# A change to a kernel

A Trainium2 kernel in raw Bass. Each change is traced through the code before it is run; then its result is given, and at the end why.

## The inputs

From the reference program:

~~~python
kernel_name = 'mk_perceiver_d1_seqx_r4_dd0b7d'
~~~

The reference program's inputs, by name, type and shape:

~~~text
x: float32 [16, 64, 256]
ctx_1024: float32 [16, 1601, 256]
L0_xattn_Wq: float32 [256, 512]
L0_xattn_Wk: float32 [256, 512]
L0_xattn_Wv: float32 [256, 512]
L0_xattn_Wo: float32 [512, 256]
L0_xattn_bo: float32 [256]
L0_attn_Wq: float32 [256, 256]
L0_attn_bq: float32 [256]
L0_attn_Wk: float32 [256, 256]
L0_attn_bk: float32 [256]
L0_attn_Wv: float32 [256, 256]
L0_attn_bv: float32 [256]
L0_attn_Wo: float32 [256, 256]
L0_attn_bo: float32 [256]
L0_ffn_w_gate: float32 [1024, 256]
L0_ffn_w_up: float32 [1024, 256]
L0_ffn_w_down: float32 [256, 1024]
~~~

## The kernel

This version passes the check below. Parts that the changes do not touch are left out, as marked.

~~~python
from contextlib import ExitStack
import concourse.bass as bass
from concourse import mybir
F32 = mybir.dt.float32
F32R = mybir.dt.float32r
BF16 = mybir.dt.bfloat16
ACT = mybir.ActivationFunctionType
ALU = mybir.AluOpType
AX = mybir.AxisListType
P = 128
BANK = 512
ROUND = 1.5 * 2.0 ** 23
MASKED = -1e30
def perceiver_layer(nc, a, out):
    NB, S, D = a["x"].shape
    M = a["ctx_nat"].shape[1]
    HID = a["xWq"].shape[1]
    DH = 64
    NH = HID // DH
    SCALE = DH ** -0.5
    KD = D // P
    NJ = NH // 2
# ... lines 23 to 30 left out
    ROWS = NB * S
    RT = ROWS // P
    EPS = 1e-5
    NG = len(GR)
    NS = NJ * NC
    AH, AD = 16, D // 16
    HO = P // AD
    F = a["w_gate"].shape[1]
    FT = F // P
    QMAX, QEPS = 127.0, 1e-5
    assert (KD, len(CH), NG, NQ, RT) == (2, NC, 4, BANK, 8) and NC == 4 and NB % 2 == 0
    x_rows = a["x"].rearrange("b s d -> (b s) d").rearrange("(r p) d -> p r d", p=P)
    out_rows = out.rearrange("b s d -> (b s) d").rearrange("(r p) d -> p r d", p=P)
    with ExitStack() as ctx:
        def sb(name, shape, dt=F32):
# ... lines 46 to 52 stand in the diff
        ident = sb("ident", [P, P])
        ident16 = sb("ident16", [P, P], BF16)
        xs = sb("xs", [P, RT, D])
        heads = sb("heads", [P, NJ, ROWS])
        wk_hi = sb("wk_hi", [P, NJ, D], F32R)
        wk_lo = sb("wk_lo", [P, NJ, D], F32R)
        wv_hi = sb("wv_hi", [P, KD, HID], F32R)
        wv_lo = sb("wv_lo", [P, KD, HID], F32R)
        raw_t = sb("raw_t", [P, 2, KD, BANK])
# ... lines 62 to 77 left out
        rinv = sb("rinv", [P, 2, NJ])
        stats = sb("stats", [P, RT, 6])
# ... lines 80 to 87 left out
        xnT, wq = (prob1[:, at:at + KD * n].rearrange("p (k r) -> p k r", k=KD)
                   for at, n in ((RT * D, ROWS), (RT * D + KD * ROWS, HID)))
        PW = 2 * P
        up8 = sb("up8", [P, KD * F], BF16)
        w_q8 = [heads[:, :, 0:PW].bitcast(BF16), up8[:, :].rearrange("p (n c) -> p n c", n=NJ),
                heads[:, :, PW:2 * PW].bitcast(BF16)]
        bias_qkv = sb("bias_qkv", [P, 3, KD])
        bias_q = sb("bias_q", [P, KD])
# ... lines 96 to 101 stand in the diff
        w_mean = sb("w_mean", [P, 3])
        w_scale = sb("w_scale", [P, 3])
        hid_k = sb("hid_k", [P, 3])
        prob0 = prob[:, 0, :, :].rearrange("p j m -> p (j m)")
        w_raw = [prob0[:, n * KD * F:(n + 1) * KD * F] for n in range(3)]
        sq_raw = raw_t[:, :, :, :].rearrange("p a k n -> p a (k n)")
        ct_hi_f = ct_hi[:, :, :].rearrange("p k m -> p (k m)")
        ct_lo_f = ct_lo[:, :, :].rearrange("p k m -> p (k m)")
        def parts_at(m, n):
            return tuple(f[:, m:m + n * D].rearrange("p (k d) -> p k d", k=n) for f in (ct_hi_f, ct_lo_f))
# ... lines 112 to 124 stand in the diff
        xn_f = both[:, :, at:at + D]
        relu = both[:, :, at:at + F]
# ... lines 127 to 134 stand in the diff
        def pair_parts(at, n, w):
            return tuple(f[:, at:at + n * w].rearrange("p (k r) -> p k r", k=n) for f in (cn_hi_f, cn_lo_f))
        h_in = pair_parts(0, NJ, PW)
# ... lines 138 to 151 stand in the diff
        mv_p = sb("mv_p", [P, 2, 2, 2])
        var_p = sb("var_p", [P, 2, 2])
        rstd_p = sb("rstd_p", [P, 2, 2])
        spare = sb("spare", [P, 4])
        (amax, aclip, ainv, ascale, a2, c_h, hmax, hraw, habs, hinv, hscale, out_k) = (
            sb(name, [P, 2]) for name in ("amax", "aclip", "ainv", "ascale", "a2", "c_h", "hmax", "hraw", "habs", "hinv",
                                          "hscale", "out_k"))
        wkT = prob[:, 0, 1, 0:NJ * D].rearrange("p (k n) -> p k n", k=NJ)
# ... lines 160 to 197 left out
        w_lo_ok = sem("w_lo_ok")
        ot_ok = sem("ot_ok")
        heads_ok = sem("heads_ok")
# ... lines 201 to 216 stand in the diff
        masks_ok = sem("masks_ok")
        causal_ok = sem("causal_ok")
        wabs_ok = sem("wabs_ok")
# ... lines 220 to 224 left out
        wround_ok = sem("wround_ok")
        wq8_ok = sem("wq8_ok")
        hidk_ok = sem("hidk_ok")
# ... lines 228 to 235 stand in the diff
        def starts(b):
            return isinstance(b, int) and b == 0
        NG_Q = 2 * KD
        FOLD_AT = 6
        pair_ps = [b[:, :].rearrange("p (j b r) -> p j b r", j=2, b=2) for b in misc_ps]
        block = ctx.enter_context(nc.Block())
# ... lines 242 to 248 left out
        def _(sp):
# ... lines 250 to 253 left out
            def load_n(b, g):
# ... lines 255 to 259 left out
                else:
                    sp.dma_start(raw_n[0:LAST, g % 2, 0, :], a["ctx_nat"][b, lo * P:M, :]).then_inc(ld_n[g % 2], 16)
# ... lines 262 to 327 left out
        def _(pool):
# ... lines 329 to 366 left out
            for h in range(2):
                here = slice(h * RT // 2, (h + 1) * RT // 2)
# ... lines 369 to 377 left out
            pool.affine_select(out=causal2[:, :, :], in_=causal2[:, :, :], compare_op=ALU.is_ge, fill=MASKED,
                               base=0, pattern=[[-S, 2], [-1, S]], channel_multiplier=1).then_inc(masks_ok, 1)
            pool.affine_select(out=own[:, :], in_=own[:, :], compare_op=ALU.is_ge, fill=0.0,
                               base=0, pattern=[[-AD, HO]], channel_multiplier=1).then_inc(masks_ok, 1)
            pool.wait_ge(masks_ok, 5)
            pool.affine_select(out=own[:, :], in_=own[:, :], compare_op=ALU.is_ge, fill=0.0,
                               base=AD - 1, pattern=[[AD, HO]], channel_multiplier=-1).then_inc(masks_ok, 1)
            pool.wait_ge(xn_ok, RT)
            pool.wait_ge(ld_w, 48)
            pool.tensor_tensor(xs[:, :, :], xs[:, :, :], bo_bc.unsqueeze(1).broadcast_to([P, RT, D]),
                               ALU.add).then_inc(bo_ok, 1)
# ... lines 389 to 396 left out
            def split_square(n, slot_):
                pool.wait_ge(sq_hi_ok, n + 1)
                pool.tensor_tensor(ct_lo_f[:, n * 4 * D:(n + 1) * 4 * D], sq_raw[:, slot_, :],
                                   ct_hi_f[:, n * 4 * D:(n + 1) * 4 * D].bitcast(F32), ALU.subtract
                                   ).then_inc(sq_lo_ok, 1)
            split_square(0, 0)
            split_n(NB - 1, 1)
            split_square(1, 1)
# ... lines 405 to 414 stand in the diff
            def rstd_of(n, stage, p):
                pool.wait_ge(T["var" + stage], p + 1)
                pool.tensor_tensor(rstd_p[:, n, :], var_p[:, n, :], nhalf[:, 0:2], ALU.pow).then_inc(T["rstd" + stage], 1)
            def keep_x(p):
                pool.tensor_copy(xs[:, bass.ds(p * 2, 2), :], x_f).then_inc(T["kept"], 1)
            def add_bias(p):
                pool.wait_ge(T["xn1"], p * 2 + 2)
                if not starts(p):
                    pool.wait_ge(T["xn2"], p * 2)
# ... lines 424 to 433 stand in the diff
                add_bias(i + 1)
            rstd_of(1, "2", RT // 2 - 1)
            keep_x(RT // 2 - 1)
        @block.scalar
        def _(act):
            def split_t(b, c, scored):
# ... lines 440 to 443 left out
                act.activation(ct_hi[:, :, lo:hi], raw_t[:, c % 2, :, 0:hi - lo], ACT.Copy).then_inc(t_hi_ok, 1)
            def split_n(b, g, read):
# ... lines 446 to 450 left out
                act.activation(cn_hi[0:n, lo:hi, :], raw_n[0:n, g % 2, 0:hi - lo, :], ACT.Copy).then_inc(n_hi_ok, 1)
            def exps(b, par, j):
                act.wait_ge(nmax_ok, b * 3 + max(j, 1))
                act.activation(prob[:, par, j, :], prob[:, par, j, :], ACT.Exp, bias=nmax[:, par, j:j + 1],
                               scale=1.0, accum_out=rsum[:, par, j:j + 1]).then_inc(exp_ok, 1)
            def split_qp(pair, g):
                m, k = g // KD, g % KD
                act.wait_ge(qp_ok, pair * NG_Q + (g + 1))
                act.activation(qp_hi[:, :, k, 2 * m * P:2 * (m + 1) * P].rearrange("p b (j r) -> p j b r", j=2),
                               pair_ps[g % 2], ACT.Copy).then_inc(qp_hi_ok, 1)
# ... lines 461 to 468 left out
            def heads_in(p):
                act.activation(h_in[0], heads[:, :, bass.ds(p * PW, PW)], ACT.Copy).then_inc(T["heads_hi"], 1)
# ... lines 471 to 543 left out
            def round_weights(n):
                act.wait_ge(wscale_ok, 1)
                act.activation(w_raw[n], w_raw[n], ACT.Copy, bias=ROUND, scale=w_scale[:, n:n + 1]).then_inc(wround_ok, 1)
            round_weights(0)
            split_acc(NB - 1, 1)
            round_weights(1)
# ... lines 550 to 590 stand in the diff
                    act.activation(hid[:, t, :], hid[:, t, :], ACT.Copy, bias=ROUND, scale=hscale[:, t:t + 1]
                                   ).then_inc(T["hround"], 1)
            def split_o(p):
                act.wait_ge(T["ot"], p + 1)
                for k in range(KD):
                    act.activation(oT[0][:, k, :], a_ps[1][:, k * PW:(k + 1) * PW], ACT.Identity,
                                   bias=bias_qkv[:, 2, k:k + 1], scale=1.0).then_inc(T["ot_hi"], 1)
# ... lines 598 to 610 stand in the diff
                    take_gate(pf)
                    square_gate(pf)
                if pa is not None:
                    exp_turn(pa)
                if pa is not None:
                    split_o(pa)
                if pf is not None:
                    round_hidden(pf)
                    take_hq(pf)
# ... lines 620 to 625 left out
        def _(dve):
            def take_scores(b, par, n):
# ... lines 628 to 630 left out
                dve.tensor_scalar(prob[:, par, j, lo:hi], score_ps[n % 2][:, 0:hi - lo], SCALE, None,
                                  ALU.mult, ALU.max, accum_out=cmax[:, par, j, c:c + 1]).then_inc(score_out, 1)
            def row_max(b, par, j):
                lo = 0 if j == 1 else j
                dve.wait_ge(score_out, b * NS + (j + 1) * NC)
                dve.tensor_reduce(nmax[:, par, lo:j + 1], cmax[:, par, lo:j + 1, :],
                                  AX.X, ALU.max, negate=True).then_inc(nmax_ok, 1)
# ... lines 638 to 648 left out
            def place_q(pair, m):
# ... lines 650 to 652 left out
                for h in range(2):
                    rows = slice(h * DH, (h + 1) * DH)
                    q = heads[rows, tiles_, bass.ds(pair * 2 * S, 2 * S)].rearrange("p j (b q) -> p j b q", b=2)
                    here = slice(h * S, (h + 1) * S)
# ... lines 657 to 673 left out
            def take_heads(pair):
                for m in range(2):
                    dve.wait_ge(ot_ok, pair * 2 + (m + 1))
                    for h in range(2):
                        rows = slice(h * DH, (h + 1) * DH)
# ... lines 679 to 682 left out
            def heads_in(p):
                src = heads[:, :, bass.ds(p * PW, PW)]
                dve.wait_ge(T["heads_hi"], p + 1)
                dve.tensor_tensor(h_in[1], src, h_in[0].bitcast(F32), ALU.subtract).then_inc(T["heads_lo"], 1)
# ... lines 687 to 755 left out
            dve.tensor_copy(ident16[:, :], ident[:, :]).then_inc(ident_ok, 1)
# ... lines 757 to 765 left out
            dve.wait_ge(q_out, 2 * NJ)
# ... lines 767 to 775 left out
            def weights_q(n):
                dve.wait_ge(wround_ok, n + 1)
                dve.tensor_scalar(w_q8[n], w_raw[n].rearrange("p (n c) -> p n c", n=NJ), ROUND - 1.0, ROUND, ALU.max, ALU.subtract).then_inc(wclip_ok, 1)
                dve.wait_ge(wclip_ok, n + 1)
                dve.tensor_scalar(w_q8[n], w_q8[n], 1.0, None, ALU.min).then_inc(wq8_ok, 1)
            def statistics(n, stage, p, x):
# ... lines 782 to 790 stand in the diff
            def normalise_rows(n, stage, p, x, xn_):
                dve.wait_ge(T["rstd" + stage], p + 1)
                for t in range(2):
                    dve.tensor_scalar(xn_[:, t, :], x[:, t, :], mv_p[:, n, t, 0:1], rstd_p[:, n, t:t + 1],
                                      ALU.subtract, ALU.mult).then_inc(T["xn" + stage], 1)
            def add_cross(p, banks=a_ps):
                if not starts(p):
                    dve.wait_ge(T["bias"], p)
                for t in range(2):
                    dve.wait_ge(T["y1"], p * 2 + (t + 1))
                    dve.tensor_tensor(x_a[:, t, :].unsqueeze(1), banks[2 * t][:, 0:D].unsqueeze(1),
                                      xs[:, bass.ds(p * 2 + t, 1), :], ALU.add).then_inc(T["x1"], 1)
            def split_x(p):
# ... lines 804 to 852 stand in the diff
                    dve.scalar_tensor_tensor(out=oT[1][:, k, :], in0=a_ps[1][:, k * PW:(k + 1) * PW],
                                             scalar=bias_qkv[:, 2, k:k + 1], in1=oT[0][:, k, :].bitcast(F32),
                                             op0=ALU.add, op1=ALU.subtract).then_inc(T["ot_lo"], 1)
            def add_attention(p):
                dve.wait_ge(T["bias"], p + 1)
                for t in range(2):
                    dve.wait_ge(T["y2"], p * 2 + (t + 1))
                    dve.tensor_tensor(x_f[:, t, :], a_ps[3 - 2 * t][:, 0:D], x_f[:, t, :], ALU.add).then_inc(T["x2"], 1)
# ... lines 861 to 867 stand in the diff
                    dve.wait_ge(T["xn2"], p * 2 + (t + 1))
                    dve.tensor_reduce(amax[:, t:t + 1], xn_f[:, t, :], AX.X, ALU.max, apply_absolute_value=True
# ... lines 870 to 873 left out
                dve.reciprocal(ainv[:, :], aclip[:, :]).then_inc(T["ainv"], 1)
                dve.wait_ge(T["ainv"], p + 1)
                dve.tensor_scalar(ascale[:, :], ainv[:, :], QMAX, None, ALU.mult).then_inc(T["ascale"], 1)
                dve.wait_ge(T["ascale"], p + 1)
# ... lines 878 to 886 stand in the diff
                dve.scalar_tensor_tensor(out=c_h[:, :], in0=a2[:, :], scalar=hid_k[:, 1:2], in1=aclip[:, :],
                                         op0=ALU.mult, op1=ALU.mult).then_inc(T["c"], 1)
            def hidden(p):
# ... lines 890 to 901 stand in the diff
                dve.wait_ge(T["hmax"], p * 2 + 2)
                dve.wait_ge(T["c"], p + 1)
                dve.tensor_tensor(hraw[:, :], hmax[:, :], c_h[:, :], ALU.mult).then_inc(T["hraw"], 1)
                dve.wait_ge(T["hraw"], p + 1)
                dve.tensor_scalar(habs[:, :], hraw[:, :], QEPS, None, ALU.max).then_inc(T["habs"], 1)
                dve.wait_ge(T["habs"], p + 1)
                dve.reciprocal(hinv[:, :], habs[:, :]).then_inc(T["hinv"], 1)
                dve.wait_ge(T["hinv"], p + 1)
# ... lines 910 to 919 stand in the diff
                for t in range(2):
                    dve.wait_ge(T["y3"], p * 2 + (t + 1))
                    dve.scalar_tensor_tensor(out=xs[:, bass.ds(p * 2 + t, 1), :], in0=f_ps[2 * t + 1][:, 0:D].unsqueeze(1),
                                             scalar=out_k[:, t:t + 1], in1=xs[:, bass.ds(p * 2 + t, 1), :],
                                             op0=ALU.mult, op1=ALU.add).then_inc(T["x3"], 1)
            def step(pa, pf):
# ... lines 926 to 940 stand in the diff
                if pf is None:
                    add_cross(pa + 1, f_ps)
                    statistics(0, "1", pa + 1, x_a)
                    normalise_rows(0, "1", pa + 1, x_a, xn_a)
                    dve.wait_ge(T["heads_lo"], 2)
                    weights_q(2)
                if pf is not None:
                    hidden(pf)
                if pa is not None:
                    take_outputs(pa)
                if pf is not None:
                    hidden_scales(pf)
# ... lines 953 to 959 stand in the diff
                        normalise_rows(0, "1", pa + 1, x_a, xn_a)
                if pf is None:
                    split_x(pa + 1)
                if pa is not None:
                    add_attention(pa)
                    statistics(1, "2", pa, x_f)
                    if pf is not None and not is_last(pa):
# ... lines 967 to 972 stand in the diff
            statistics(0, "1", 0, x_a)
            normalise_rows(0, "1", 0, x_a, xn_a)
# ... lines 975 to 977 left out
            dve.scalar_tensor_tensor(out=hid_k[:, 0:1], in0=w_mean[:, 0:1], scalar=QMAX ** -3, in1=w_mean[:, 0:1],
                                     op0=ALU.mult, op1=ALU.mult).then_inc(hidk_ok, 1)
            dve.wait_ge(hidk_ok, 1)
# ... lines 981 to 990 stand in the diff
                step(i + 1, i)
            step(RT // 2 - 1, RT // 2 - 2)
            step(None, RT // 2 - 1)
        @block.tensor
        def _(pe):
            def fold_q(pair, g):
                m, k = g // KD, g % KD
                if k == 0:
                    pe.wait_ge(qs_ok, pair * 4 + (2 * m + 2))
                if g >= 2:
                    pe.wait_ge(qp_lo_ok, pair * NG_Q + (g - 1))
                for j in (2 * m, 2 * m + 1):
                    for i, (w, q) in enumerate(((wk_hi, qs_hi), (wk_hi, qs_lo), (wk_lo, qs_hi))):
                        last = pe.matmul(pair_ps[g % 2][:, j % 2, :, :], w[:, j, k * P:(k + 1) * P], q[:, j, :, :],
                                         start=(j == 2 * m and i == 0), stop=(i == 2), skip_group_check=True)
                last.then_inc(qp_ok, 1)
            def scores(b, par, pair, n, first):
# ... lines 1008 to 1010 left out
                if n == 0:
                    pe.wait_ge(qp_lo_ok, pair * NG_Q + NG_Q)
# ... lines 1013 to 1018 left out
                for i, (q, c_t) in enumerate(parts):
                    for k in range(KD):
                        last = pe.matmul(o, q[:, par, k, j * P:(j + 1) * P], c_t[:, k, lo:lo + w],
                                         start=(i == 0 and k == 0), stop=(i == 2 and k == KD - 1))
                last.then_inc(score_ok, 1)
            def turn(b, par, t):
# ... lines 1025 to 1027 left out
                for j in range(NJ):
                    last = pe.transpose(turn_ps[s][0:n, j * P:(j + 1) * P], prob[:, par, j, t * P:t * P + n],
                                        ident[:, :])
                last.then_inc(turn_ok, 1)
            def pv(b, par, t):
# ... lines 1033 to 1037 left out
                for k in range(KD):
                    parts = ((cn_hi, pt_hi), (cn_hi, pt_lo), (cn_lo, pt_hi))
                    for i, (c_n, p_t) in enumerate(parts):
                        last = pe.matmul(acc_ps[par][k][:, :], c_n[0:n, t, k * P:(k + 1) * P], p_t[0:n, s, :],
                                         start=(t == 0 and i == 0), stop=(t == NT - 1 and i == 2),
                                         skip_group_check=True)
                last.then_inc(pv_ok, 1)
            def head_outputs(pair):
                pe.wait_ge(acc_lo_ok, pair * 2 * KD + 2 * KD)
                for j in range(NJ):
                    for i, (w, s) in enumerate(((wv_hi, acc_hi), (wv_hi, acc_lo), (wv_lo, acc_hi))):
                        for k in range(KD):
                            last = pe.matmul(pair_ps[j // 2][:, j % 2, :, :], w[:, k, j * P:(j + 1) * P],
# ... lines 1051 to 1082 left out
            def turn_rows(h):
                for r in range(h * RT // 2, (h + 1) * RT // 2):
# ... lines 1085 to 1087 left out
                    for k in range(KD):
                        last = pe.transpose(turn_ps[r % 2][:, k * P:(k + 1) * P], xn(r)[:, k * P:(k + 1) * P],
                                            ident[:, :])
                    last.then_inc(xt_ok, 1)
            def project_q(h, js):
                pe.wait_ge(xt_out, (h + 1) * RT // 2)
                for j in js:
                    if h == 0 and j >= 2 or j == 3:
                        pe.wait_ge(q_out, h * NJ + (j - 1))
                    for k in range(KD):
                        last = pe.matmul(q_bank(h, j)[:, :], wq[:, k, j * P:(j + 1) * P],
# ... lines 1099 to 1124 left out
            def project(o, moving, weights, nk, cols_):
                mh, ml = moving
                wh, wl = weights
                for i, (m, w) in enumerate(((mh, wh), (mh, wl), (ml, wh))):
                    for k in range(nk):
                        last = pe.matmul(o, m[:, k, cols_], w[:, k, :], start=(i == 0 and k == 0),
# ... lines 1131 to 1134 left out
            def cross_out(p, banks=a_ps):
                pe.wait_ge(T["heads_lo"], p + 1)
                for t in range(2):
                    project(banks[2 * t][:, 0:D], h_in, WO1, NJ, of_tile(t)).then_inc(T["y1"], 1)
            def turn_x(p):
                pe.wait_ge(T["xn1"], p * 2 + 2)
                for t in range(2):
                    for k in range(KD):
                        last = pe.transpose(a_ps[2][:, k * PW + t * P:k * PW + (t + 1) * P],
                                            xn_a[:, t, k * P:(k + 1) * P], ident[:, :])
                last.then_inc(T["xt"], 1)
            def qkv(p):
                pe.wait_ge(T["xt_lo"], p + 1)
                pe.wait_ge(sq_lo_ok, 3)
                for name, bank, (wh, wl) in (("k_ps", 0, AK), ("q_ps", 2, AQ)):
                    first = True
                    for o in range(KD):
                        for n, (w, x_t) in enumerate(((wh, xT[0]), (wh, xT[1]), (wl, xT[0]))):
                            for k in range(KD):
                                last = pe.matmul(a_ps[bank][:, o * PW:(o + 1) * PW], w[:, k, o * P:(o + 1) * P],
                                                 x_t[:, k, :], start=first, stop=(n == 2 and k == KD - 1),
                                                 skip_group_check=True)
                                first = False
                    last.then_inc(T[name], 1)
                if not starts(p):
                    pe.wait_ge(T["x2"], p * 2)
                for t in range(2):
# ... lines 1162 to 1215 stand in the diff
                                            o_sb[:, t, k * P:(k + 1) * P], ident[:, :])
                last.then_inc(T["ot"], 1)
            def attention_out(p):
                pe.wait_ge(T["ot_lo"], p * 2 + 2)
                for t in range(2):
# ... lines 1221 to 1230 stand in the diff
                    pe.wait_ge(T["ht_out"], p * 2 + (t + 1))
                    for g in range(FT):
                        last = pe.matmul(f_ps[2 * t + 1][:, 0:D], hqT[:, t, g * P:(g + 1) * P],
                                         w_q8[2][:, g // 2, g % 2 * D:(g % 2 + 1) * D], start=(g == 0), stop=(g == FT - 1))
                    last.then_inc(T["y3"], 1)
            def step(pa, pf):
                if pa is not None:
                    qkv(pa)
                if pf is not None:
                    turn_xq(pf)
                    inner(pf, 0, "gate")
                if pa is not None:
                    scores_a(pa)
                if pf is None:
# ... lines 1245 to 1312 left out
~~~

## The check

Each version is built for the chip and then run in the instruction-level simulator with its race detector on. The run must end, and the outputs must be finite and agree with the reference within bounds. A version can fail by a data race, a semaphore race, a deadlock, NaN or inf, wrong values, a read of memory that it has not written, or a refusal by the build. The simulator fills memory that was never written with NaN and refuses most reads of bytes that still belong to an earlier tile. The race detector takes semaphore waits and drains, with what follows from them, as order. Queue order serves between TensorE's matmuls and transposes, except in the row-tile case below; on another engine it does not order a compute instruction's write after an earlier compute instruction's read, whatever the distance. It also counts as data races, when nothing orders them, two engines on one PSUM bank and 32-partition quadrant, reads included; two matmuls from different row tiles of one tiling mode into one bank and quadrant; and two Pool instructions in which different Q7 cores both read or both write the same 16 partitions, the cores being counted from each operand's start partition. A wait on an engine's compute instruction covers its earlier compute instructions. Most reads of SBUF or PSUM bytes last written under another tensor's name are refused, padding included.

## Change 1, to the kernel above

~~~diff
--- before.py
+++ after.py
@@ -46,7 +46,8 @@
             return ctx.enter_context(nc.sbuf_tensor(name, shape, dt))
         def sem(name):
             return ctx.enter_context(nc.semaphore(name))
-        ps = [ctx.enter_context(nc.psum_tensor(f"bank{i}", [P, BANK], F32)) for i in range(8)]
+        halves = [ctx.enter_context(nc.psum_tensor(name, [P, 4, BANK], F32)) for name in ("low", "high")]
+        ps = [halves[i // 4][:, i % 4, :] for i in range(8)]
         score_ps, turn_ps = ps[0:2], ps[2:4]
         acc_ps = (ps[4:6], ps[6:8])
         misc_ps = ps[6:8]
@@ -96,6 +97,8 @@
         causal2 = sb("causal2", [P, 2, S])
         causal = sb("causal", [P, S], BF16)
         own = sb("own", [P, HO])
+        own2 = sb("own2", [P, 2])
+        bias_k2 = sb("bias_k2", [P, KD, 2])
         ones = sb("ones", [P, P])
         w_abs = sb("w_abs", [P, 3, 2])
         w_sum = sb("w_sum", [P, 3])
@@ -112,13 +115,14 @@
         WO1, (AQ, AK, AV, AO) = parts_at(0, NJ), (parts_at(NJ * D + i * KD * D, KD) for i in range(4))
         both = prob[:, :, :, :].rearrange("p t j m -> p t (j m)")
         x_a = both[:, :, 0:D]
-        q_sb = both[:, 0, D:D + KD * PW].rearrange("p (t o r) -> p t o r", t=2, o=KD)
-        k_sb = both[:, 1, D:D + KD * PW].rearrange("p (t o r) -> p t o r", t=2, o=KD)
-        at = D + KD * PW
-        k_blk = both[:, :, at:at + 4 * BANK].rearrange("p t (n h k) -> p t n h k", n=4, h=HO)
+        at = D
+        q_sb = both[:, :, at:at + KD * P].rearrange("p t (o r) -> p t o r", o=KD)
+        at += KD * P
+        k2 = both[:, :, at:at + 4 * P].rearrange("p t (o b j k) -> p t o b j k", o=KD, b=2, j=2)
+        at += 4 * P
         pT = both[:, :, at:at + AH * S].rearrange("p t (g r) -> p t g r", g=FT)
-        at += 4 * BANK
-        soft = both[:, :, at:at + AH * S].rearrange("p t (h k) -> p t h k", h=AH)
+        at += AH * S
+        soft = both[:, :, at:at + AH * S]
         at += AH * S
         x_f = both[:, :, at:at + D]
         at += D
@@ -127,8 +131,7 @@
         hid = both[:, :, at + F:at + 2 * F]
         at += 2 * F
         xn_a = both[:, :, at:at + D]
-        xq8 = both[:, :, at:at + D].bitcast(BF16)
-        xq, xqT = xq8[:, :, 0:D], xq8[:, :, D:2 * D]
+        xqT = both[:, :, at:at + D].bitcast(BF16)[:, :, 0:D]
         assert at + D <= NJ * M
         cn_hi_f = cn_hi[:, :, :].rearrange("p t d -> p (t d)")
         cn_lo_f = cn_lo[:, :, :].rearrange("p t d -> p (t d)")
@@ -138,14 +141,15 @@
         xT = pair_parts(NJ * PW, KD, PW)
         oT = pair_parts((NJ + KD) * PW, KD, PW)
         raw_n_f = raw_n[:, :, :, :].rearrange("p a t d -> p (a t d)")
-        VC = 4 * AD + 2
-        v_blk = raw_n_f[:, 0:2 * FT * VC].rearrange("p (t g c) -> p t g c", t=2, g=FT)
-        o_sb = raw_n_f[:, 2 * FT * VC:2 * FT * VC + 2 * D].rearrange("p (t d) -> p t d", t=2)
-        at = 2 * FT * VC + 2 * D
+        VC = 2 * AD + 2
+        VW = 4 * FT * VC
+        v_blk = raw_n_f[:, 0:VW].rearrange("p (t b g c) -> p t b g c", t=2, b=2, g=FT)
+        o_sb = raw_n_f[:, VW:VW + 2 * D].rearrange("p (t d) -> p t d", t=2)
+        at = VW + 2 * D
         bo2_bc = raw_n_f[:, at:at + D]
-        hq8 = sq_raw.bitcast(BF16)
-        hq, hqT = hq8[:, :, 0:F], hq8[:, :, F:2 * F]
+        hqT = sq_raw.bitcast(BF16)[:, :, 0:F]
         a_ps, f_ps = ps[0:4], ps[4:8]
+        a_all, f_all = halves
         nmax_a = sb("nmax_a", [P, 2, AH])
         rinv_a = sb("rinv_a", [P, 2, AH])
         stats_p = sb("stats_p", [P, 2, 2, 6])
@@ -201,16 +205,18 @@
         zero_q = sem("zero_q")
         T = {name: sem("t_" + name) for name in (
             "heads_hi", "heads_lo", "y1", "x1", "stats1", "mv1", "var1", "rstd1", "xn1", "xt", "xt_hi", "xt_lo",
-            "k_ps", "q_ps", "v_ps", "k_sb", "q_sb", "k_act", "k_dve", "v_sb", "score", "smax", "shifted", "exp",
+            "k_ps", "q_ps", "v_ps", "k2", "q_sb", "v_sb", "score", "smax", "shifted", "exp",
             "turned", "turned_out", "pv", "rinv", "o", "ot", "ot_hi", "ot_lo", "y2", "bias",
             "x2", "kept", "stats2", "mv2", "var2", "rstd2", "xn2", "amax", "aclip", "ainv", "ascale",
-            "xround", "xq", "xqt", "xqt_out", "gate", "up", "relu", "relu2", "hid", "hmax", "a2", "c", "hraw", "habs",
-            "hinv", "hscale", "out_k", "hround", "hq", "ht", "ht_out", "y3", "x3")}
+            "xround", "xqt", "xqt_out", "gate", "up", "relu", "relu2", "hid", "hmax", "a2", "c", "hraw", "habs",
+            "hinv", "hscale", "out_k", "hround", "ht", "ht_out", "y3", "x3")}
         ld_sq = [sem(f"ld_sq{n}") for n in range(3)]
         ld_f = [sem(f"ld_f{n}") for n in range(3)]
         ld_b = sem("ld_b")
         ld_bo2 = sem("ld_bo2")
         biasq_ok = sem("biasq_ok")
+        own2_ok = sem("own2_ok")
+        biask_ok = sem("biask_ok")
         sq_hi_ok = sem("sq_hi_ok")
         sq_lo_ok = sem("sq_lo_ok")
         zero_v = sem("zero_v")
@@ -228,8 +234,6 @@
         bo_ok = sem("bo_ok")
         def is_last(p):
             return isinstance(p, int) and p == RT // 2 - 1
-        ACT_HEADS = 5
-        keys = k_sb.rearrange("p t o (b s) -> p t (o b) s", b=2)
         PAIRS = NB // 2
         def q_bank(h, j):
             return score_ps[0] if h == 1 and j == 0 else misc_ps[j % 2]
@@ -405,10 +409,10 @@
             split_n(NB - 1, 2)
             split_n(NB - 1, 3)
             pool.wait_ge(n_lo_ok, NB * NG)
-            pool.memset(raw_n_f[:, 0:2 * FT * VC], 0.0).then_inc(zero_v, 1)
+            pool.memset(raw_n_f[:, 0:VW], 0.0).then_inc(zero_v, 1)
             pool.wait_ge(zero_v, 1)
             for h in range(2):
-                pool.memset(v_blk[h * S:(h + 1) * S, :, :, 4 * AD + h:4 * AD + h + 1], 1.0).then_inc(zero_v, 1)
+                pool.memset(v_blk[h * S:(h + 1) * S, :, :, :, 2 * AD + h:2 * AD + h + 1], 1.0).then_inc(zero_v, 1)
             pool.wait_ge(zero_v, 3)
             split_square(2, 0)
             pool.wait_ge(ld_bo2, 16)
@@ -424,10 +428,15 @@
                     pool.wait_ge(T["kept"], p)
                 pool.tensor_tensor(x_f, x_a, bo2_bc.unsqueeze(1).broadcast_to([P, 2, D]), ALU.add
                                    ).then_inc(T["bias"], 1)
+            def heads_in(p):
+                pool.wait_ge(T["heads_hi"], p + 1)
+                pool.tensor_tensor(h_in[1], heads[:, :, bass.ds(p * PW, PW)], h_in[0].bitcast(F32), ALU.subtract
+                                   ).then_inc(T["heads_lo"], 1)
             rstd_of(0, "1", 0)
             pool.wait_ge(wq8_ok, 2)
             add_bias(0)
             with pool.Fori(0, RT // 2 - 1) as i:
+                heads_in(i + 1)
                 rstd_of(0, "1", i + 1)
                 rstd_of(1, "2", i)
                 keep_x(i)
@@ -550,41 +559,49 @@
             act.wait_ge(ld_b, 48)
             act.activation(bias_q[:, :], bias_qkv[:, 0, :], ACT.Copy, scale=AD ** -0.5).then_inc(biasq_ok, 1)
             act.wait_ge(biasq_ok, 1)
+            act.wait_ge(biask_ok, KD)
+            act.wait_ge(zero_v, 3)
             def split_x(p):
                 act.wait_ge(T["xt"], p + 1)
                 act.activation(xT[0], a_ps[2][:, :].rearrange("p (k r) -> p k r", k=KD), ACT.Copy).then_inc(T["xt_hi"], 1)
             def take_qk(p):
-                for name, o_sb_, bank, bias, scale in (("k", k_sb, 0, bias_qkv[:, 1, :], 1.0),
-                                                       ("q", q_sb, 2, bias_q[:, :], AD ** -0.5)):
-                    act.wait_ge(T[name + "_ps"], p + 1)
-                    for o in range(KD):
-                        act.activation(o_sb_[:, :, o, :], a_ps[bank][:, o * PW:(o + 1) * PW].rearrange("p (t r) -> p t r", t=2),
-                                       ACT.Identity, bias=bias[:, o:o + 1], scale=scale).then_inc(T[name + "_sb"], 1)
-                    if name == "k":
-                        act.wait_ge(T["k_sb"], p * 2 + 2)
-                        for h in range(ACT_HEADS):
-                            act.activation(k_blk[:, :, :, h, :], keys, ACT.Copy, scale=own[:, h:h + 1]
-                                           ).then_inc(T["k_act"], 1)
+                act.wait_ge(T["k_ps"], p + 1)
+                for o in range(KD):
+                    for j in range(2):
+                        act.activation(k2[:, :, o, :, j, :],
+                                       a_ps[0][:, o * PW:(o + 1) * PW].rearrange("p (t b s) -> p t b s", t=2, b=2),
+                                       ACT.Identity, bias=bias_k2[:, o, j:j + 1], scale=own2[:, j:j + 1]
+                                       ).then_inc(T["k2"], 1)
+                act.wait_ge(T["q_ps"], p + 1)
+                for o in range(KD):
+                    act.activation(q_sb[:, :, o, :], a_ps[2][:, o * PW:(o + 1) * PW].rearrange("p (t r) -> p t r", t=2),
+                                   ACT.Identity, bias=bias_q[:, o:o + 1], scale=AD ** -0.5).then_inc(T["q_sb"], 1)
+            def take_v(p):
+                for t in range(2):
+                    act.wait_ge(T["v_ps"], p * 2 + (t + 1))
+                    for b in range(2):
+                        for h in range(2):
+                            act.activation(
+                                v_blk[h * S:(h + 1) * S, t, b, :, h * AD:(h + 1) * AD],
+                                a_ps[2 * t + 1][b * S:(b + 1) * S, 0:D].rearrange("p (g h d) -> p g h d", h=2, d=AD)[:, :, h, :],
+                                ACT.Copy).then_inc(T["v_sb"], 1)
             def take_gate(p):
                 for t in range(2):
                     act.wait_ge(T["gate"], p * 2 + (t + 1))
-                    for o in range(2):
-                        act.activation(relu[:, t, o * BANK:(o + 1) * BANK], f_ps[2 * t + o][:, :], ACT.Relu
-                                       ).then_inc(T["relu"], 1)
+                    act.activation(relu[:, t, :].rearrange("p (o n) -> p o n", o=2), f_all[:, 2 * t:2 * t + 2, :], ACT.Relu
+                                   ).then_inc(T["relu"], 1)
             def square_gate(p):
                 for t in range(2):
-                    act.wait_ge(T["relu"], p * 4 + (2 * t + 2))
+                    act.wait_ge(T["relu"], p * 2 + (t + 1))
                     act.activation(relu[:, t, :], relu[:, t, :], ACT.Square).then_inc(T["relu2"], 1)
             def exp_turn(p):
                 for t in range(2):
-                    act.wait_ge(T["shifted"], p * 4 + (2 * t + 2))
-                    act.activation(soft[:, t, :, :], soft[:, t, :, :], ACT.Exp).then_inc(T["exp"], 1)
+                    act.wait_ge(T["shifted"], p * 2 + (t + 1))
+                    act.activation(soft[:, t, :], soft[:, t, :], ACT.Exp).then_inc(T["exp"], 1)
                 for t in range(2):
                     act.wait_ge(T["turned"], p * 2 + (t + 1))
-                    for o in range(2):
-                        act.activation(pT[:, t, 4 * o:4 * o + 4, :],
-                                       a_ps[2 * t + o][:, :].rearrange("p (g r) -> p g r", g=4), ACT.Copy
-                                       ).then_inc(T["turned_out"], 1)
+                    act.activation(pT[:, t, :, :].rearrange("p (n g) r -> p n (g r)", n=2),
+                                   a_all[:, 2 * t:2 * t + 2, :], ACT.Copy).then_inc(T["turned_out"], 1)
             def round_hidden(p):
                 act.wait_ge(T["hscale"], p + 1)
                 for t in range(2):
@@ -598,13 +615,15 @@
             def take_hq(p):
                 for t in range(2):
                     act.wait_ge(T["ht"], p * 2 + (t + 1))
-                    act.activation(hqT[:, t, :], f_ps[2 * t][:, :].bitcast(BF16), ACT.Copy).then_inc(T["ht_out"], 1)
+                    act.activation(hqT[:, t, :].rearrange("p (o n) -> p o n", o=2), f_all[:, 2 * t:2 * t + 2, :],
+                                   ACT.Copy, bias=-ROUND).then_inc(T["ht_out"], 1)
             def step(pa, pf):
                 if pa is not None:
                     split_x(pa)
                     if pf is None:
                         round_weights(2)
                     take_qk(pa)
+                    take_v(pa)
                 if pa is not None and not is_last(pa):
                     heads_in(pa + 1)
                 if pf is not None:
@@ -782,9 +801,9 @@
                 for t in range(2):
                     dve.wait_ge(T["x" + stage], p * 2 + (t + 1))
                     dve.bn_stats(stats_p[:, n, t, :], x[:, t, :]).then_inc(T["stats" + stage], 1)
-                for t in range(2):
-                    dve.wait_ge(T["stats" + stage], p * 2 + (t + 1))
-                    dve.memset(spare[:, n * 2 + t:n * 2 + t + 1], 0.0)
+                dve.wait_ge(T["stats" + stage], p * 2 + 2)
+                dve.memset(spare[:, n:n + 1], 0.0)
+                for t in range(2):
                     dve.bn_aggr(mv_p[:, n, t, :], stats_p[:, n, t, :]).then_inc(T["mv" + stage], 1)
                 dve.wait_ge(T["mv" + stage], p * 2 + 2)
                 dve.tensor_scalar(var_p[:, n, :], mv_p[:, n, :, 1], EPS, None, ALU.add).then_inc(T["var" + stage], 1)
@@ -804,49 +823,28 @@
                 dve.wait_ge(T["xt_hi"], p + 1)
                 dve.tensor_tensor(xT[1], a_ps[2][:, :].rearrange("p (k r) -> p k r", k=KD), xT[0].bitcast(F32),
                                   ALU.subtract).then_inc(T["xt_lo"], 1)
-            def take_k(p):
-                dve.wait_ge(T["k_sb"], p * 2 + 2)
-                for h in range(ACT_HEADS, HO):
-                    dve.tensor_scalar(k_blk[:, :, :, h, :], keys, own[:, h:h + 1], None, ALU.mult).then_inc(T["k_dve"], 1)
-            def take_v(p):
-                for t in range(2):
-                    dve.wait_ge(T["v_ps"], p * 2 + (t + 1))
-                    for b in range(2):
-                        for h in range(2):
-                            dve.tensor_scalar(
-                                v_blk[h * S:(h + 1) * S, t, :, (2 * b + h) * AD:(2 * b + h + 1) * AD],
-                                a_ps[2 * t + 1][b * S:(b + 1) * S, 0:D].rearrange("p (g h d) -> p g h d", h=2, d=AD)[:, :, h, :],
-                                1.0, None, ALU.mult).then_inc(T["v_sb"], 1)
             def take_scores_a(p):
                 for t in range(2):
                     dve.wait_ge(T["score"], p * 2 + (t + 1))
-                    for o in range(2):
-                        dve.tensor_reduce(nmax_a[:, t, o * HO:(o + 1) * HO],
-                                          a_ps[2 * t + o][:, :].rearrange("p (h k) -> p h k", h=HO),
-                                          AX.X, ALU.max, negate=True).then_inc(T["smax"], 1)
-                    for o in range(2):
-                        dve.wait_ge(T["smax"], p * 4 + (2 * t + o + 1))
-                        dve.tensor_tensor(soft[:, t, o * HO:(o + 1) * HO, :],
-                                          a_ps[2 * t + o][:, :].rearrange("p (h k) -> p h k", h=HO),
-                                          nmax_a[:, t, o * HO:(o + 1) * HO].unsqueeze(2).broadcast_to([P, HO, S]),
-                                          ALU.add).then_inc(T["shifted"], 1)
+                    sums = a_all[:, :, t * 2 * P:(t + 1) * 2 * P].rearrange("p a (h k) -> p a h k", k=S)
+                    dve.tensor_reduce(nmax_a[:, t, :].rearrange("p (a h) -> p a h", a=4), sums, AX.X, ALU.max, negate=True
+                                      ).then_inc(T["smax"], 1)
+                    dve.wait_ge(T["smax"], p * 2 + (t + 1))
+                    dve.tensor_tensor(soft[:, t, :].rearrange("p (a h k) -> p a h k", a=4, k=S), sums,
+                                      nmax_a[:, t, :].rearrange("p (a h) -> p a h", a=4).unsqueeze(3)
+                                      .broadcast_to([P, 4, 4, S]), ALU.add).then_inc(T["shifted"], 1)
             def take_outputs(p):
                 for t in range(2):
                     dve.wait_ge(T["pv"], p * 2 + (t + 1))
-                    for o in range(2):
-                        sums = a_ps[2 * t + o][:, 0:4 * VC].rearrange("p (g c) -> p g c", c=VC)
-                        dve.reciprocal(rinv_a[:, t, o * HO:(o + 1) * HO].rearrange("p (g h) -> p g h", h=2),
-                                       sums[:, :, 4 * AD:VC]).then_inc(T["rinv"], 1)
-                    for o in range(2):
-                        dve.wait_ge(T["rinv"], p * 4 + (2 * t + o + 1))
-                        for b in range(2):
-                            rows = slice(b * S, (b + 1) * S)
-                            sums = a_ps[2 * t + o][rows, 0:4 * VC].rearrange("p (g c) -> p g c", c=VC)
-                            dve.tensor_tensor(
-                                o_sb[rows, t, o * P:(o + 1) * P].rearrange("p (g h d) -> p g h d", h=2, d=AD),
-                                sums[:, :, 2 * b * AD:2 * (b + 1) * AD].rearrange("p g (h d) -> p g h d", h=2),
-                                rinv_a[rows, t, o * HO:(o + 1) * HO].rearrange("p (g h) -> p g h", h=2).unsqueeze(3)
-                                .broadcast_to([S, 4, 2, AD]), ALU.mult).then_inc(T["o"], 1)
+                    sums = a_ps[2 * t][:, 0:FT * VC].rearrange("p (g c) -> p g c", c=VC)
+                    dve.reciprocal(rinv_a[:, t, :].rearrange("p (g h) -> p g h", h=2),
+                                   sums[:, :, 2 * AD:VC]).then_inc(T["rinv"], 1)
+                    dve.wait_ge(T["rinv"], p * 2 + (t + 1))
+                    dve.tensor_tensor(
+                        o_sb[:, t, :].rearrange("p (g h d) -> p g h d", h=2, d=AD),
+                        sums[:, :, 0:2 * AD].rearrange("p g (h d) -> p g h d", h=2),
+                        rinv_a[:, t, :].rearrange("p (g h) -> p g h", h=2).unsqueeze(3).broadcast_to([P, FT, 2, AD]),
+                        ALU.mult).then_inc(T["o"], 1)
             def split_o(p):
                 dve.wait_ge(T["ot_hi"], p * 2 + 2)
                 for k in range(KD):
@@ -861,7 +859,7 @@
             def take_xq(p):
                 for t in range(2):
                     dve.wait_ge(T["xqt"], p * 2 + (t + 1))
-                    dve.tensor_scalar(xqT[:, t, :], f_ps[2 * t + 1][:, :].bitcast(BF16)[:, 0:D], 1.0, None, ALU.mult
+                    dve.tensor_scalar(xqT[:, t, :], f_ps[2 * t + 1][:, 0:D], ROUND, None, ALU.subtract
                                       ).then_inc(T["xqt_out"], 1)
             def quantise_x(p):
                 for t in range(2):
@@ -878,9 +876,6 @@
                 for t in range(2):
                     dve.tensor_scalar(xn_f[:, t, :], xn_f[:, t, :], ascale[:, t:t + 1], ROUND, ALU.mult, ALU.add
                                       ).then_inc(T["xround"], 1)
-                for t in range(2):
-                    dve.wait_ge(T["xround"], p * 2 + (t + 1))
-                    dve.tensor_scalar(xq[:, t, :], xn_f[:, t, :], ROUND, None, ALU.subtract).then_inc(T["xq"], 1)
             def scale_of_hidden(p):
                 dve.tensor_tensor(a2[:, :], aclip[:, :], aclip[:, :], ALU.mult).then_inc(T["a2"], 1)
                 dve.wait_ge(T["a2"], p + 1)
@@ -890,12 +885,10 @@
                 for t in range(2):
                     dve.wait_ge(T["relu2"], p * 2 + (t + 1))
                     dve.wait_ge(T["up"], p * 2 + (t + 1))
-                    for o in range(2):
-                        here = slice(o * BANK, (o + 1) * BANK)
-                        dve.tensor_tensor(hid[:, t, here], f_ps[2 * t + o][:, :], relu[:, t, here], ALU.mult
-                                          ).then_inc(T["hid"], 1)
-                for t in range(2):
-                    dve.wait_ge(T["hid"], p * 4 + (2 * t + 2))
+                    dve.tensor_tensor(hid[:, t, :].rearrange("p (o n) -> p o n", o=2), f_all[:, 2 * t:2 * t + 2, :],
+                                      relu[:, t, :].rearrange("p (o n) -> p o n", o=2), ALU.mult).then_inc(T["hid"], 1)
+                for t in range(2):
+                    dve.wait_ge(T["hid"], p * 2 + (t + 1))
                     dve.tensor_reduce(hmax[:, t:t + 1], hid[:, t, :], AX.X, ALU.max, apply_absolute_value=True
                                       ).then_inc(T["hmax"], 1)
             def hidden_scales(p):
@@ -910,10 +903,6 @@
                 dve.scalar_tensor_tensor(out=hscale[:, :], in0=hinv[:, :], scalar=QMAX, in1=c_h[:, :],
                                          op0=ALU.mult, op1=ALU.mult).then_inc(T["hscale"], 1)
                 dve.tensor_scalar(out_k[:, :], habs[:, :], hid_k[:, 2:3], None, ALU.mult).then_inc(T["out_k"], 1)
-            def quantise_hidden(p):
-                for t in range(2):
-                    dve.wait_ge(T["hround"], p * 2 + (t + 1))
-                    dve.tensor_scalar(hq[:, t, :], hid[:, t, :], ROUND, None, ALU.subtract).then_inc(T["hq"], 1)
             def add_ffn(p):
                 dve.wait_ge(T["out_k"], p + 1)
                 dve.wait_ge(T["kept"], p + 1)
@@ -926,15 +915,8 @@
                 if pf is not None:
                     normalise_rows(1, "2", pf, x_f, xn_f)
                     quantise_x(pf)
-                if pa is not None:
-                    take_k(pa)
                 if pf is not None:
                     take_xq(pf)
-                if pa is not None:
-                    take_v(pa)
-                    if not is_last(pa):
-                        heads_in(pa + 1)
-                if pf is not None:
                     scale_of_hidden(pf)
                 if pa is not None:
                     take_scores_a(pa)
@@ -953,7 +935,6 @@
                 if pa is not None:
                     split_o(pa)
                 if pf is not None:
-                    quantise_hidden(pf)
                     if pa is not None and not is_last(pa):
                         add_cross(pa + 1)
                         statistics(0, "1", pa + 1, x_a)
@@ -967,6 +948,12 @@
                         split_x(pa + 1)
                 if pf is not None:
                     add_ffn(pf)
+            dve.wait_ge(masks_ok, 6)
+            dve.tensor_reduce(own2[:, :], own[:, :].rearrange("p (a j) -> p j a", j=2), AX.X, ALU.add).then_inc(own2_ok, 1)
+            dve.wait_ge(ld_b, 48)
+            dve.wait_ge(own2_ok, 1)
+            for o in range(KD):
+                dve.tensor_scalar(bias_k2[:, o, :], own2[:, :], bias_qkv[:, 1, o:o + 1], None, ALU.mult).then_inc(biask_ok, 1)
             weights_q(0)
             split_acc(NB - 1, 1)
             add_cross(0)
@@ -981,10 +968,8 @@
             dve.tensor_tensor(hid_k[:, 1:2], hid_k[:, 0:1], w_mean[:, 1:2], ALU.mult).then_inc(hidk_ok, 1)
             dve.tensor_scalar(hid_k[:, 2:3], w_mean[:, 2:3], 1.0 / QMAX, None, ALU.mult).then_inc(hidk_ok, 1)
             dve.wait_ge(hidk_ok, 3)
-            dve.wait_ge(masks_ok, 6)
             for h in range(2):
                 dve.tensor_copy(causal[h * S:(h + 1) * S, :], causal2[h * S:(h + 1) * S, h, :]).then_inc(causal_ok, 1)
-            dve.wait_ge(zero_v, 3)
             dve.wait_ge(bo_ok, 1)
             step(0, None)
             with dve.Fori(0, RT // 2 - 2) as i:
@@ -1162,54 +1147,59 @@
                     project(a_ps[2 * t + 1][:, 0:D], xT, AV, KD, of_tile(t)).then_inc(T["v_ps"], 1)
             def turn_xq(p):
                 for t in range(2):
-                    pe.wait_ge(T["xq"], p * 2 + (t + 1))
+                    pe.wait_ge(T["xround"], p * 2 + (t + 1))
                     for k in range(KD):
-                        last = pe.transpose(f_ps[2 * t + 1][:, :].bitcast(BF16)[:, k * P:(k + 1) * P],
-                                            xq[:, t, k * P:(k + 1) * P], ident16[:, :])
+                        last = pe.transpose(f_ps[2 * t + 1][:, k * P:(k + 1) * P], xn_f[:, t, k * P:(k + 1) * P],
+                                            ident[:, :])
                     last.then_inc(T["xqt"], 1)
             def inner(p, m, name, ts=(0, 1)):
                 for t in ts:
                     if m == 0:
                         pe.wait_ge(T["xqt_out"], p * 2 + (t + 1))
                     else:
-                        pe.wait_ge(T["relu"], p * 4 + (2 * t + 2))
+                        pe.wait_ge(T["relu"], p * 2 + (t + 1))
                     for o in range(2):
                         for k in range(KD):
                             last = pe.matmul(f_ps[2 * t + o][:, :], xqT[:, t, k * P:(k + 1) * P],
                                              w_q8[m][:, 2 * k + o, :], start=(k == 0), stop=(k == KD - 1))
                     last.then_inc(T[name], 1)
             def scores_a(p):
-                for t in range(2):
-                    if t == 0:
-                        pe.wait_ge(causal_ok, 2)
-                        pe.wait_ge(T["k_act"], p * ACT_HEADS + ACT_HEADS)
-                        pe.wait_ge(T["k_dve"], p * (HO - ACT_HEADS) + (HO - ACT_HEADS))
-                        pe.wait_ge(T["q_sb"], p * 2 + 2)
-                    pe.wait_ge(T["v_sb"], p * 8 + (4 * t + 4))
+                pe.wait_ge(causal_ok, 2)
+                pe.wait_ge(T["k2"], p * 4 + 4)
+                pe.wait_ge(T["q_sb"], p * 2 + 2)
+                pe.wait_ge(T["v_sb"], p * 8 + 8)
+                for a in range(4):
+                    pe.matmul(a_ps[a][:, :], ident16[:, :], causal[:, :].unsqueeze(1).broadcast_to([P, HO, S]),
+                              start=True, stop=False, skip_group_check=True)
+                for t in range(2):
                     for o in range(KD):
-                        pe.matmul(a_ps[2 * t + o][:, :], ident16[:, :],
-                                  causal[:, :].unsqueeze(1).broadcast_to([P, HO, S]), start=True, stop=False,
-                                  skip_group_check=True)
                         for b in range(2):
-                            last = pe.matmul(a_ps[2 * t + o][b * S:(b + 1) * S, :], q_sb[:, t, o, b * S:(b + 1) * S],
-                                             k_blk[:, t, 2 * o + b, :, :], start=False, stop=True, skip_group_check=True)
+                            for a in range(4):
+                                rows = slice(a * 2 * AD, (a + 1) * 2 * AD)
+                                last = pe.matmul(a_ps[a][b * S:(b + 1) * S, (2 * t + o) * P:(2 * t + o + 1) * P],
+                                                 q_sb[rows, t, o, b * S:(b + 1) * S], k2[rows, t, o, b, :, :],
+                                                 start=False, stop=True, skip_group_check=True)
                     last.then_inc(T["score"], 1)
             def turn_soft(p, ts):
+                pe.wait_ge(T["shifted"], p * 2 + 2)
                 for t in ts:
                     pe.wait_ge(T["exp"], p * 2 + (t + 1))
                     for g in range(FT):
                         last = pe.transpose(a_ps[2 * t + g // 4][:, g % 4 * P:(g % 4 + 1) * P],
-                                            soft[:, t, 2 * g:2 * g + 2, :], ident[:, :])
+                                            soft[:, t, g * P:(g + 1) * P], ident[:, :])
                     last.then_inc(T["turned"], 1)
             def values(p):
                 for t in range(2):
-                    pe.wait_ge(T["turned_out"], p * 4 + (2 * t + 2))
-                    for g in range(FT):
-                        last = pe.matmul(a_ps[2 * t + g // 4][:, g % 4 * VC:(g % 4 + 1) * VC], pT[:, t, g, :],
-                                         v_blk[:, t, g, :], start=(g % 4 == 0), stop=True, skip_group_check=True)
+                    pe.wait_ge(T["turned_out"], p * 2 + (t + 1))
+                    for b in range(2):
+                        for g in range(FT):
+                            pair = g % KD * 4 + g // KD
+                            last = pe.matmul(a_ps[2 * t][b * S:(b + 1) * S, pair * VC:(pair + 1) * VC],
+                                             pT[:, t, g, b * S:(b + 1) * S], v_blk[:, t, b, pair, :],
+                                             start=(g == 0), stop=True, skip_group_check=True)
                     last.then_inc(T["pv"], 1)
             def turn_o(p):
-                pe.wait_ge(T["o"], p * 8 + 8)
+                pe.wait_ge(T["o"], p * 2 + 2)
                 for t in range(2):
                     for k in range(KD):
                         last = pe.transpose(a_ps[1][:, k * PW + t * P:k * PW + (t + 1) * P],
@@ -1221,10 +1211,10 @@
                     project(a_ps[3 - 2 * t][:, 0:D], oT, AO, KD, of_tile(t)).then_inc(T["y2"], 1)
             def turn_hq(p):
                 for t in range(2):
-                    pe.wait_ge(T["hq"], p * 2 + (t + 1))
+                    pe.wait_ge(T["hround"], p * 2 + (t + 1))
                     for g in range(FT):
-                        last = pe.transpose(f_ps[2 * t][:, :].bitcast(BF16)[:, g * P:(g + 1) * P],
-                                            hq[:, t, g * P:(g + 1) * P], ident16[:, :])
+                        last = pe.transpose(f_ps[2 * t + g // 4][:, g % 4 * P:(g % 4 + 1) * P],
+                                            hid[:, t, g * P:(g + 1) * P], ident[:, :])
                     last.then_inc(T["ht"], 1)
             def ffn_out(p):
                 for t in range(2):
~~~

### Trace

**Step 1, the hunks in order.**
1. Eight PSUM tensors become `low` and `high`, each [P, 4, 512]. `ps[i]` is bank i of that pair.
2. `own2` [P,2] and `bias_k2` [P,KD,2] are added.
3. The `prob` layout per t becomes x_a, q_sb, k2 (512), pT (1024), soft (1024), x_f and so on. `xq` goes.
4. `v_blk` becomes (t, b, g, 34), VW = 1088. `hq` goes. `a_all` and `f_all` name the halves.
5. Semaphores: k_sb, k_act, k_dve, xq and hq go. k2, own2_ok and biask_ok come.
6. Pool: zeroing and ones of the new `v_blk`. `heads_in` for pairs 1 to 3 moves here.
7. ACT: k2, q_sb and v evacuations. Two-bank reads for relu, pT and hqT.
8. DVE: one memset spacer. Score reduce and shift over all four banks. Outputs from one bank. No xq/hq. New own2/bias_k2 setup.
9. PE: fp32 transposes of rounded values. Scores as 32-row tiles, one bank per row tile. `values` into bank 2t.

**Step 2, shapes and heads.** D = 256, AD = 16, HO = 8, AH = 16, S = 64, FT = 8 (from F = 1024 and P = 128). `own2[:, j]` sums `own[:, 2a+j]`, so it is 1 where (p//16)%2 = j. k2 = own2·k + own2·bias, which is the masked key. A 32-row slice a holds heads 2a and 2a+1 of chunk o, so the column block (o, j, key) of bank a is head 8o+2a+j. The shift writes soft as (a, (o j), k). Block g of 128 is a = g//2, o = g%2, and `pair = g % KD * 4 + g // KD` gives 4o+a, the head pair in natural order. `v_blk[..., pair, :]` agrees with the (g h d) split in `take_v`. The values are right.

**Step 3, row tiles.** Do different row tiles meet in one bank? The matmul writes `a_ps[a]` from `rows = slice(a * 2 * AD, (a + 1) * 2 * AD)`, so row tile a goes only to bank a. Start partitions 0, 32, 64, 96 and output partitions 0 or 64 are legal tile positions. The causal matmul uses the full array, another tiling mode, and starts each bank with `start=True`. It sets the bits of all 512 columns, and the later `start=False` matmuls add. This closes.

**Step 4, who reads the scores and when.** In `scores_a`, `last.then_inc(T["score"], 1)` stands inside `for t`, so p = 0 gives value 1 after t = 0 and value 2 after t = 1. For t = 0 the columns written are `(2*t+o)*P`, 0 to 255 of banks 0, 1, 2 and 3. For t = 1 they are columns 256 to 511 of the same four banks, on the same partitions 0 to 127. Between the two trips PE has no wait.

DVE for t = 0 does `dve.wait_ge(T["score"], p * 2 + (t + 1))`, that is 1, then reads `sums = a_all[:, :, 0:256]`: banks 0 to 3, all partitions. Can PE's t = 1 matmuls be in flight then? They are issued right after the t = 0 ones and wait on nothing from DVE. The bytes are disjoint, but the banks and quadrants are the same. The Trainium skill's page on PSUM says two engines on one bank and 32-partition quadrant at once collide even at disjoint columns, and that guarding must go by bank and quadrant. Does another line order them? The new `pe.wait_ge(T["shifted"], p * 2 + 2)` is in `turn_soft`, after both score trips, and protects only the transposes. The old code gave t its own banks 2t and 2t+1, so its per-t signal was enough. Here it is not. The reduce and the shift for t = 0 are both unordered with PE's sixteen t = 1 matmuls. This occurs in the first step, p = 0.

**Step 5, other PSUM sharing.** `turn_soft` t = 0 writes banks 0 and 1 after shifted 2, so the DVE reads are done. `values` t = 0 writes bank 0 after turned_out 1, while ACT may read banks 2 and 3: disjoint. `take_outputs` t = 0 reads bank 0 while PE writes bank 2. `take_v` reads bank 1 while PE writes bank 3. On the f side, `turn_hq` t uses banks 2t and 2t+1, and `ffn_out` rewrites 2t+1 only after `ht_out`. `inner` "up" t waits relu 2p+t+1, now one increment per t, matching. These close.

**Step 6, counts.** k2: 2·2 = 4 per pair, wait p*4+4. v_sb: 2·2·2 = 8, wait p*8+8. smax and shifted are 2 per pair, as waited. o is 2 per pair. biask_ok is KD = 2. `own` is complete at masks_ok 6, waited by DVE before `own2`.

**Step 7, Pool `heads_in`.** Does it overwrite h_in[1] before PE has read it? It waits heads_hi p+1. ACT issues that activation after `take_v`, which waited v_ps of the previous pair, and PE's cross_out precedes it. PE completes in order, so the read is finished. DVE's wait for heads_lo 2 in step(0, None) is fed by Pool's first trip, which needs only heads_hi 2 after `add_bias(0)`, so no cycle appears in the printed lines.

**Step 8, operands.** fp32 PE transposes into fp32 PSUM are legal. ACT writes bf16 only to SBUF. Pool touches SBUF only. `bias=-ROUND` takes integers back exactly, the same arithmetic as the DVE subtraction. `prob` and `raw_n` views stay under their own tensor names, and v_blk zeros cover VW. The four-bank DVE read has three free dims, within the 4-D operand form.

**Step 9, weighing.** The build should accept the kernel, the values are sound and the counts agree. The fault is the t = 0 DVE read of banks 0 to 3 beside PE's t = 1 writes there. No wait orders them on any schedule, so the race detector is expected to report it at the first attention step.

Verdict before the run: it fails with a data race (chance of passing: 4 in 100).

### Result

The version failed with a data race.

~~~text
PsumBankConflict: PSUM bank conflict (core 0): DVE READ(low) and the earlier PE WRITE(low) both use PSUM bank 0, partitions 0-31, and nothing orders them: the earlier instruction is PE instruction #4126 and engine DVE is only synchronized with PE instructions through #4117.
Prior Instruction I-4674 :  PE Matmult out=[dt.float32@low_set+384:[[2048, 64], [1, 128]]] in=[dt.float32@prob_set+7172:[[12808, 32], [1, 128]], dt.float32@prob_set+6788:[[12808, 32], [1, 64]]] start_tensor_calc=False stop_tensor_calc=True tile_size=(32, 64) tile_position=(0, 0) 
Current Instruction I-2214 : DVE TensorReduce wait:S[t_score]>=1 out=[dt.float32@nmax_a_set:[[32, 128], [1, 16]]] in=[dt.float32@low_set:[[2048, 128], [512, 4], [64, 4], [1, 64]]] op=AluOpType.max axis=AxisListType.X negate=True  update:S[t_smax]++1
~~~

## Trying a fix

Step 4 found it: #4126 is a t = 1 score matmul (columns from 384), while `t_score>=1` covers only #4117. Both passes must finish first. Separately, the packed layout puts `xn_a` at 5376 to 5632, inside `w_raw[2]` (4096 to 6144); the old start, 6144, cleared it.

~~~diff
--- before.py
+++ after.py
@@ -130,5 +130,5 @@
         relu = both[:, :, at:at + F]
         hid = both[:, :, at + F:at + 2 * F]
-        at += 2 * F
+        at = 3 * KD * F
         xn_a = both[:, :, at:at + D]
         xqT = both[:, :, at:at + D].bitcast(BF16)[:, :, 0:D]
@@ -826,5 +826,5 @@
             def take_scores_a(p):
                 for t in range(2):
-                    dve.wait_ge(T["score"], p * 2 + (t + 1))
+                    dve.wait_ge(T["score"], p * 2 + 2)
                     sums = a_all[:, :, t * 2 * P:(t + 1) * 2 * P].rearrange("p a (h k) -> p a h k", k=S)
                     dve.tensor_reduce(nmax_a[:, t, :].rearrange("p (a h) -> p a h", a=4), sums, AX.X, ALU.max, negate=True
~~~

Waiting for both score increments orders all reads of `low` after the t = 1 writes; PE needs no `shifted` before them, so no cycle arises. `xn_a` would otherwise be written over the third weight before `weights_q(2)`, giving wrong values. It now ends at 6400, within NJ * M = 6404, past `hid`, which ends at 5376. The remaining risk is another hidden fault in left-out step order or aliases. Chance of passing: 82 in 100.

The patched version passed the check.

The run confirms, in the simulator only since the patched version was not run on a chip, that waiting for both increments cures the bank conflict. The wait adds no order beyond what the shared banks need. It gives up the overlap of DVE's t = 0 reads with PE's t = 1 matmuls. The `xn_a` move was not tested alone, so the run does not prove that it was needed; the printed lines support it.

## Why change 1 failed

The deciding rule, in the Trainium skill's PSUM page, is ordering by bank and quadrant, not by address. Before the change t owned banks 2t and 2t+1, which protected the per-t signal. By that page a chip is harmed when the two overlap: `PSUM_COLLISION`, status 1004, and wrong data for the reader even at disjoint columns. The overlap on a chip is not run.

The trace in hindsight. The forecast of a data race was right. Step 4 decided it, and its sixteen t = 1 matmuls recount as 2·2·4. Step 8 checked the tensor names of the `prob` views, not what they overlay.

DVE's `step(0, None)` runs `normalise_rows` into `xn_a` before `weights_q(2)` reads `w_raw[2]`, so in the t = 0 half of `prob` it overwrites weights still needed. The trace named no second fault and so missed that overlay; step 9's "the values are sound" does not hold. The first run stopped at the bank conflict and the patched version moved `xn_a` as well, so wrong values from the overlay are read from the code, not shown by a run.

Step 2 (contents of `own`), step 6 (masks_ok reaching 6) and step 7 (`cross_out` ahead of `qkv`) rest partly on left-out lines. The patched version keeps the row-tile matmuls, the key masking, the Pool `heads_in` and the fp32 transposes, so its pass settles those doubts for the simulator.

To carry over. When a change spreads work that each loop trip kept in its own PSUM banks over banks shared by all trips, check that a per-trip semaphore does not release another engine's access while later trips still write the same bank and quadrant, even at other columns. When it also repacks a buffer, check what each moved view now overlays and whether those bytes are still needed.
